# A change to a kernel

A Trainium2 kernel in raw Bass. Each change is traced through the code before it is run; then its result is given, and at the end why.

## The inputs

From the reference program:

~~~python
kernel_name = 'mk_vit_tower_d1_tok_img2048_r4_cd74d9'
~~~

The reference program's inputs, by name, type and shape:

~~~text
x: float32 [16, 256, 64, 2]
L0_tok_log_dt: float32 [256]
L0_tok_B_ri: float32 [256, 64, 2]
L0_tok_inv_A_real: float32 [256, 64]
L0_tok_A_imag: float32 [256, 64]
L0_attn_w_qkv: float32 [512, 1536]
L0_attn_b_qkv: float32 [1536]
L0_attn_pool_q: float32 [4, 512]
L0_attn_w_lm_qkv: float32 [512, 1536]
L0_attn_b_lm_qkv: float32 [1536]
L0_attn_w_lm_out: float32 [512, 512]
L0_attn_b_lm_out: float32 [512]
L0_attn_w_l2t_q: float32 [512, 512]
L0_attn_b_l2t_q: float32 [512]
L0_attn_w_l2t_out: float32 [512, 512]
L0_attn_b_l2t_out: float32 [512]
L0_attn_w_lm_kv: float32 [512, 1024]
L0_attn_b_lm_kv: float32 [1024]
L0_attn_w_out: float32 [512, 512]
L0_attn_b_out: float32 [512]
L0_attn_w_gate: float32 [512, 32]
L0_attn_b_gate: float32 [32]
L0_ffn_w_gate: float32 [2048, 512]
L0_ffn_w_up: float32 [2048, 512]
L0_ffn_w_down: float32 [512, 2048]
~~~

## The kernel

This version passes the check below. Parts that the changes do not touch are left out, as marked.

~~~python
import math
from contextlib import ExitStack, contextmanager
import concourse.bass as bass
import numpy as np
from concourse import mybir
ALU = mybir.AluOpType
ACT = mybir.ActivationFunctionType
AX = mybir.AxisListType
F32 = mybir.dt.float32
BF16 = mybir.dt.bfloat16
FP8 = mybir.dt.float8e4
U32 = mybir.dt.uint32
P = 128
BATCH = 16
TOK = 256
D = 512
NST = 64
# ... lines 18 to 20 left out
S = 64
# ... lines 22 to 24 left out
I = 2048
# ... lines 26 to 33 left out
CONSTS = [("ident", P), ("rope_c", 2 * DH), ("rope_s", 2 * DH), ("par", 2), ("causal", 2 * S), ("headm", 8),
          ("gmask", 2 * NL), ("rvalid", 2), ("lmask", P), ("iota_a", 64), ("iota_b", 8), ("off_r", 1),
# ... lines 36 to 41 left out
NCONST = _o
def shape_constants():
# ... lines 44 to 53 left out
    c["par"] = np.stack([(p // DH) % 2 == 0, (p // DH) % 2 == 1], 1)
# ... lines 55 to 62 left out
    c["iota_a"] = np.tile(np.arange(64), (P, 1))
    c["iota_b"] = np.tile(np.arange(8), (P, 1))
    im = p >= NST
# ... lines 66 to 69 left out
class Steps:
    def __init__(self, eng, sem, per=0, turn=None):
        self.eng, self.sem, self.per, self.turn, self.n = eng, sem, per, turn, 0
    def mark(self, ins):
        ins.then_inc(self.sem, 1)
        self.n += 1
        return self.n
    def wait(self, n):
        self.eng.wait_ge(self.sem, n if self.turn is None else self.turn * self.per + n)
    def __call__(self, ins):
        self.wait(self.mark(ins))
    def end(self):
        assert self.n == self.per, f"steps per turn: {self.n}"
class PerTile:
    def __init__(self, sem, per=1):
        self.sem, self.per = sem, per
    def credit(self, eng):
        eng.sem_inc(self.sem, 2 * self.per)
    def upto(self, t, j=None):
# ... lines 89 to 95 stand in the diff
    ROWS = 65
    NCH = TOK // CH
    ctx = ExitStack()
    with ctx:
        def sb(name, shape, dt=F32):
            return ctx.enter_context(nc.sbuf_tensor(name, shape, dt))
        def sem(name):
            return nc.alloc_semaphore(name)
        cst = K.cst
        xin = sb("tk_xin", [P, 2, BATCH, NST * 2])
        ldt = sb("tk_ldt", [P, 2])
        iar = sb("tk_iar", [P, 2, NST])
        aim = sb("tk_aim", [P, 2, NST])
        bri = sb("tk_bri", [P, 2, NST, 2])
        nat = sb("tk_nat", [P, 28, 2, NST])
        big = sb("tk_big", [P, 2])
        cst64 = sb("tk_c64", [P, 3, TOK])
        par = sb("tk_par", [P, 4, TOK])
        X = sb("tk_x", [P, 2, TOK, BATCH])
        ER = sb("tk_er", [P, TOK, 64])
        W = sb("tk_w", [P, 2, TOK, 8])
        Pb = sb("tk_pb", [P, 2, TOK, 8])
        L = sb("tk_l", [P, 2, 2, CH, P])
        WA, WB = (L[:, k, 0].rearrange("p t (m b) -> p (t m) b", b=8) for k in range(2))
        lead = [cst64[:].rearrange("p q t -> p (q t)").bitcast(BF16).rearrange("p (c e n) -> p c e n", e=2, n=NST),
                bri[:].rearrange("p a n r -> p (a n r)").bitcast(BF16).rearrange("p (c e n) -> p c e n", e=2, n=NST)]
        HEAD = 3 * NCH // 4
        chunks = [slice(0, HEAD), slice(HEAD, NCH)]
        col = nat[:, 16:20].rearrange("p k a n -> p (k a n)").bitcast(BF16).rearrange("p (t a) -> p t a", t=CH)
        neg = iar[:].rearrange("p a n -> p (a n)").bitcast(BF16)[:, 0:P]
        sn = xin[:, 0].rearrange("p c n -> p (c n)").rearrange("p (u t a) -> p u t a", u=2, t=CH)
# ... lines 127 to 132 stand in the diff
        R, hs = (W[:, k].rearrange("p t b -> p (t b)").rearrange("p (u t a) -> p u t a", u=2, t=CH)
                 for k in range(2))
        pw = ctx.enter_context(nc.psum_tensor("tk_ps", [P, 8, 512], F32))
        ps = [pw[:, i] for i in range(8)]
        ps67 = pw[:, 6:8].rearrange("p k n -> p (k n)")
        dup4 = L[:, 0, 0, 0:8].rearrange("p t (q e m) -> p (t q) e m", q=1, e=1).rearrange(
            "p (q a) e m -> p q a (e m)", a=2)
        xdup = ER[:, 0:2 * BATCH * 4].rearrange("p (r a c e) n -> p r a c (e n)", r=2, a=2, c=BATCH)
        def c(name):
            a, b = CAT[name]
            return cst[:, a:b]
        ident = c("ident")
        tau = c("tau")
        s_ld = sem("tk_ld")
        s_x = sem("tk_xld")
        s_xd = sem("tk_xdup")
        s_act = sem("tk_act")
        s_nat = sem("tk_natd")
        s_tr = sem("tk_tr")
        s_par = sem("tk_parc")
        s_xtr = sem("tk_xtr")
        s_ev = sem("tk_ev")
        s_er0 = sem("tk_er0")
        s_er = sem("tk_er1")
        s_wph = sem("tk_wph")
        s_wsn = sem("tk_wsn")
        s_pb = sem("tk_pbd")
        s_lead = sem("tk_lead")
        s_col = sem("tk_col")
# ... lines 162 to 167 stand in the diff
        fr_ready = sem("tk_fr_ready")
        half_ready = sem("tk_half_ready")
        mid_ready = sem("tk_mid_ready")
        tr_ready = sem("tk_tr_ready")
        sin_ready = sem("tk_sin_ready")
        r_ready = sem("tk_r_ready")
        l_ready = sem("tk_l_ready")
        mm_ready = sem("tk_mm_ready")
        hs_ready = sem("tk_hs_ready")
        out_done = [sem(f"tk_out_done{u}") for u in range(2)]
        s_dve = sem("tk_dve")
        block = ctx.enter_context(nc.Block())
        @block.sync
        def _(sp):
            sp.dma_start(cst[:], consts_d).then_inc(s_ld, 16)
            sp.dma_start(ldt[:], A["L0_tok_log_dt"].rearrange("(a p) -> p a", p=P)).then_inc(s_ld, 16)
            sp.dma_start(iar[:], A["L0_tok_inv_A_real"].rearrange("(a p) n -> p a n", p=P)).then_inc(s_ld, 16)
            sp.dma_start(aim[:], A["L0_tok_A_imag"].rearrange("(a p) n -> p a n", p=P)).then_inc(s_ld, 16)
            sp.dma_start(bri[:], A["L0_tok_B_ri"].rearrange("(a p) n r -> p a n r", p=P)).then_inc(s_ld, 16)
            for a in range(2):
                sp.dma_start(xin[:, a], A["x"][:, a * P:(a + 1) * P].rearrange("c p n r -> p c (n r)")
                             ).then_inc(s_x, 16)
            bias, gate0 = A["L0_attn_b_qkv"], 2 * D + D // 2
            sp.dma_start(K.bias_rows[:, 0:gate0], bias[0:gate0].partition_broadcast(P)).then_inc(K.s_bias, 16)
# ... lines 192 to 197 stand in the diff
            sp.wait_ge(s_turnw, 16 * PARTS)
            sp.wait_ge(s_lead, 6)
            for i in range(PARTS):
                for g, some in zip(lead, chunks):
                    for e in range(2):
                        sp.dma_start(g[CH * i:CH * i + CH, :, e],
                                     turn_d[i].rearrange("(c t) n -> t c n", t=CH)[:, some]).then_inc(s_turn, 16)
            for ch in range(NCH):
                sp.wait_ge(hs_ready, ch + 1)
                sp.dma_start(h_d[ch * CH:(ch + 1) * CH].rearrange("t c (b a) -> (c b) t a", a=64), hs[:, ch % 2]
                             ).then_inc(out_done[ch % 2], 16)
            for u in range(2):
                sp.wait_ge(out_done[u], 16 * (NCH // 2))
        @block.scalar
        def _(act):
            act.wait_ge(s_ld, 80)
            act.activation(nat[:, 0, 0, 0:2], ldt[:], ACT.Exp).then_inc(s_act, 1)
            act.activation(nat[:, 1], iar[:], ACT.Exp).then_inc(s_act, 1)
            act.wait_ge(s_nat, 1)
            act.activation(nat[:, 10], nat[:, 9], ACT.Ln).then_inc(s_act, 1)
            act.wait_ge(s_nat, 2)
            act.activation(nat[:, 11], nat[:, 12], ACT.Arctan).then_inc(s_act, 1)
            act.wait_ge(s_x, 32)
            for ri in range(2):
                for a in range(2):
                    src = xin[:, a].rearrange("p c (n r) -> p c n r", r=2)[:, :, :, ri]
# ... lines 224 to 242 stand in the diff
                act.wait_ge(rr_ready, ch + 1)
                act.activation(nb, nf, ACT.Identity, bias=big[:, 1:2]).then_inc(n_ready, 1)
            def sines(ch):
                act.wait_ge(fr_ready, ch + 1)
                if ch >= 2:
                    act.wait_ge(r_ready, ch - 1)
                act.activation(sn[:, ch % 2].rearrange("p t a -> p (t a)"), ps67, ACT.Sin, scale=TWO_PI
                               ).then_inc(sin_ready, 1)
            def turned(ch):
                for k in range(2):
                    act.wait_ge(half_ready, 2 * ch + k + 1)
                    if ch >= 2:
                        act.wait_ge(tr_ready, ch - 1)
                    act.activation(mid[:, ch % 2, 4 * k:4 * k + 4], ps[ch % 2 * 2 + k].rearrange(
                        "p (j q) -> p j q", j=4), ACT.Copy).then_inc(mid_ready, 1)
            def tokens(ch):
                act.wait_ge(tr_ready, ch + 1)
                if ch >= 2:
                    act.wait_ge(out_done[ch % 2], 16 * (ch // 2))
                for k in range(2):
                    ins = act.activation(hs[:, ch % 2, 8 * k:8 * k + 8], ps[4 + k].rearrange(
                        "p (t a) -> p t a", t=8), ACT.Copy)
# ... lines 265 to 269 left out
            for ch in range(NCH):
                if ch + 1 < NCH:
                    sines(ch + 1)
                turned(ch)
                if ch + 2 < NCH:
# ... lines 275 to 277 left out
            tokens(NCH - 1)
        @block.gpsimd
        def _(pool):
            pool.wait_ge(s_parts, PARTS)
            pool.memset(col[64:65], 1.0).then_inc(s_col, 1)
            pool.wait_ge(s_wph, 2)
# ... lines 284 to 288 left out
        def _(dve):
# ... lines 290 to 297 left out
            dt = nat[:, 0, 0, 0:2]
            hdt, ear, zr, zi = nat[:, 0, 1, 0:2], nat[:, 1], nat[:, 3], nat[:, 4]
# ... lines 300 to 302 left out
            mz, pz, zz, dd, nn, rd, x, t1 = (nat[:, k] for k in (5, 6, 7, 8, 13, 14, 15, 16))
# ... lines 304 to 311 left out
            st(dve.tensor_tensor(x, x, zz, ALU.subtract))
            st(dve.reciprocal(rd, dd))
            st(dve.tensor_tensor(nn, nn, rd, ALU.mult))
            dve.tensor_scalar(nat[:, 9], nn, 1e-18, None, ALU.max).then_inc(s_nat, 1)
            ay, ax, mn, mx = (nat[:, k] for k in (17, 18, 19, 20))
# ... lines 317 to 324 left out
            dve.tensor_tensor(nat[:, 12], mn, mx, ALU.mult).then_inc(s_nat, 1)
            c2, gre, gim, t2 = (nat[:, k] for k in (21, 26, 27, 22))
# ... lines 327 to 331 left out
            st(dve.tensor_tensor(t2, bi, mz, ALU.mult))
            st.mark(dve.tensor_tensor(gre, gre, t1, ALU.subtract))
            st(dve.tensor_tensor(gim, gim, t2, ALU.add))
            st.mark(dve.tensor_tensor(gre, gre, c2, ALU.mult))
            st(dve.tensor_tensor(gim, gim, c2, ALU.mult))
            r, u, s1, s2 = (nat[:, k] for k in (24, 25, 23, 2))
            dve.wait_ge(s_act, 4)
            st.mark(dve.tensor_scalar(r, nat[:, 10], 0.5, None, ALU.mult))
            st.mark(dve.tensor_tensor(s1, ay, ax, ALU.is_gt))
            st.mark(dve.tensor_scalar(s2, x, 0.0, None, ALU.is_lt))
            st(dve.tensor_scalar(u, nat[:, 11], 1.0 / (2 * math.pi), None, ALU.mult))
            for sel, turn in ((s1, 0.25), (s2, 0.5)):
                st(dve.tensor_scalar(t1, u, -2.0, turn, ALU.mult, ALU.add))
                st(dve.tensor_tensor(t1, t1, sel, ALU.mult))
                st(dve.tensor_tensor(u, u, t1, ALU.add))
            st(dve.tensor_scalar(t1, zi, 0.0, None, ALU.is_lt))
            st(dve.tensor_scalar(t1, t1, -2.0, 1.0, ALU.mult, ALU.add))
            st(dve.tensor_tensor(u, u, t1, ALU.mult))
            for e in range(2):
# ... lines 351 to 356 stand in the diff
            dve.tensor_copy(part[1], rest).then_inc(s_parts, 1)
            dve.wait_ge(s_parts, 2)
            st(dve.tensor_tensor(rest, rest, part[1], ALU.subtract))
            dve.tensor_copy(part[2], rest).then_inc(s_parts, 1)
            st(dve.tensor_tensor(spread[0:64], c("ident")[0:64, 0:CH], c("ident")[0:64, CH:2 * CH], ALU.add))
            st(dve.tensor_tensor(spread[0:64], spread[0:64], c("ident")[0:64, 2 * CH:3 * CH], ALU.add))
            dve.tensor_tensor(col[0:64], spread[0:64, :, None].to_broadcast([64, CH, 64]),
                              c("iota_a")[0:64, None, :].to_broadcast([64, CH, 64]), ALU.mult).then_inc(s_col, 1)
            dve.tensor_scalar(neg, c("ident"), -1.0, None, ALU.mult).then_inc(s_col, 1)
            st.mark(dve.memset(K.eps[:], EPS_LN))
            st.mark(dve.tensor_copy(K.identb[:], c("ident")))
            for k in range(2):
                dve.wait_ge(s_tr, k + 1)
                dve.tensor_copy(par[:, :, k * P:(k + 1) * P], ps[k].rearrange("p (q t) -> p q t", q=4)
                                ).then_inc(s_par, 1)
            dve.wait_ge(s_par, 2)
            ib = c("iota_b")[:, None, :].to_broadcast([P, TOK, 8])
            c64 = cst64
            st.mark(dve.tensor_scalar(c64[:, 0], par[:, 0], 64.0, None, ALU.mult))
            st.mark(dve.tensor_scalar(c64[:, 1], par[:, 1], 64.0, None, ALU.mult))
            st(dve.tensor_scalar(c64[:, 2], par[:, 1], 64.0, ROUND, ALU.mult, ALU.add))
            dve.tensor_tensor(WA, c64[:, 0, :, None].to_broadcast([P, TOK, 8]), ib, ALU.mult).then_inc(s_wph, 1)
            st(dve.tensor_scalar(c64[:, 2], c64[:, 2], ROUND, None, ALU.subtract))
            st(dve.tensor_tensor(c64[:, 1], c64[:, 1], c64[:, 2], ALU.subtract))
            st(dve.tensor_tensor(WB, c64[:, 1, :, None].to_broadcast([P, TOK, 8]), ib, ALU.mult))
            for w in range(2):
# ... lines 383 to 395 stand in the diff
            st.mark(dve.tensor_tensor(Pb[:, 0], W[:, 0], g_re, ALU.mult))
            st.mark(dve.tensor_tensor(WA, W[:, 1], g_im, ALU.mult))
            st.mark(dve.tensor_tensor(Pb[:, 1], W[:, 1], g_re, ALU.mult))
            st(dve.tensor_tensor(WB, W[:, 0], g_im, ALU.mult))
            st(dve.tensor_tensor(Pb[:, 0], Pb[:, 0], WA, ALU.add))
            dve.tensor_tensor(Pb[:, 1], Pb[:, 1], WB, ALU.subtract).then_inc(s_pb, 1)
            dve.wait_ge(s_pb, 1)
            dve.wait_ge(s_ev, 16)
            for ch in range(NCH):
# ... lines 405 to 417 stand in the diff
            pe.wait_ge(s_nat, 3)
            for a in range(2):
                for q in range(4):
                    ins = pe.transpose(ps[a][:, q * P:(q + 1) * P], dup4[:, q, a], ident)
                ins.then_inc(s_tr, 1)
            for k in range(16):
                ri, q, a = k // 8, k % 4, (k % 8) // 4
                pe.wait_ge(s_xd, ri * 2 + a + 1)
                if k >= 8:
                    pe.wait_ge(s_ev, k - 7)
                elif k >= 6:
                    pe.wait_ge(s_par, k - 5)
                for j in range(4):
                    ins = pe.transpose(ps[(k + 2) % 8][:, j * P:(j + 1) * P], xdup[:, ri, a, 4 * q + j], ident)
                ins.then_inc(s_xtr, 1)
            pe.wait_ge(s_ev, 16)
            pe.wait_ge(s_turn, 64 * PARTS)
            pe.wait_ge(s_lead, 6)
            pe.wait_ge(s_col, 3)
            def turns_of(ch):
                if ch:
                    pe.wait_ge(sin_ready, ch)
                for k in range(2):
                    g = lead[ch // HEAD][0:ROWS, ch % HEAD]
                    ins = pe.matmul(ps[6 + k], g.rearrange("p e n -> p (e n)"),
                                    col[0:ROWS, 8 * k:8 * k + 8].rearrange("p t a -> p (t a)"), start=True, stop=True)
                ins.then_inc(ph_ready, 1)
            def whole_off(ch):
                pe.wait_ge(n_ready, ch + 1)
                for k in range(2):
                    ins = pe.matmul(ps[6 + k], neg, nb[:, 512 * k:512 * k + 512], start=False, stop=True,
                                    skip_group_check=True)
                ins.then_inc(fr_ready, 1)
            def products(ch, b):
                u = ch % 2
                for j in range(4 * b, 4 * b + 4):
                    for k in range(2):
                        for half in range(2):
                            t = 2 * j + half
                            ins = pe.matmul(ps[u * 2 + b][64 * half:64 * half + 64, (j % 4) * P:(j % 4) * P + P],
                                            R[:, u, t], L[:, u, k, t], start=k == 0, stop=k == 1)
                ins.then_inc(half_ready, 1)
            def back(ch):
                pe.wait_ge(mid_ready, 2 * ch + 2)
                if ch:
                    pe.wait_ge(hs_ready, ch)
                for j in range(PAIRS):
# ... lines 465 to 470 stand in the diff
                pe.wait_ge(l_ready, 2 * ch + 2)
                pe.wait_ge(r_ready, ch + 1)
                if ch >= 2:
                    pe.wait_ge(mid_ready, 2 * ch - 2)
                products(ch, 0)
                if ch + 1 < NCH:
                    whole_off(ch + 1)
                products(ch, 1)
                if ch + 2 < NCH:
                    turns_of(ch + 2)
                if ch:
                    back(ch - 1)
            back(NCH - 1)
def three_parts(nc, dve, st, row, parts, tmp):
    st(dve.tensor_copy(parts[0:1, 0], row))
    st(dve.tensor_tensor(tmp, row, parts[0:1, 0], ALU.subtract))
    st(dve.tensor_copy(parts[0:1, 1], tmp))
    st(dve.tensor_tensor(tmp, tmp, parts[0:1, 1], ALU.subtract))
    st(dve.tensor_copy(parts[0:1, 2], tmp))
class PoolAttention:
    def __init__(self, nc, ctx, name):
        def sb(n, shape, dt=F32):
            return ctx.enter_context(nc.sbuf_tensor(f"{name}_{n}", shape, dt))
# ... lines 494 to 517 left out
    def vector_max(self, dve, t, bank):
        dve.wait_ge(self.scores.sem, self.scores.upto(t))
        dve.tensor_reduce(self.nmax[:], bank[:, 0:P].rearrange("p (b s) -> p b s", b=2), AX.X, ALU.max,
                          negate=True).then_inc(self.max.sem, 1)
    def scalar_exp(self, act, t, bank):
        act.wait_ge(self.max.sem, self.max.upto(t))
        for b in range(2):
            ins = act.activation(self.pa[:, b], bank[:, b * S:(b + 1) * S], ACT.Exp, bias=self.nmax[:, b:b + 1],
                                 accum_out=self.sum[:, b:b + 1])
        ins.then_inc(self.exp.sem, 1)
    def vector_norm(self, dve, t, st):
        dve.wait_ge(self.exp.sem, self.exp.upto(t))
        st(dve.reciprocal(self.sum[:], self.sum[:]))
        dve.tensor_tensor(self.pa[:], self.pa[:], self.sum[:, :, None].to_broadcast([P, 2, S]), ALU.mult
# ... lines 532 to 535 left out
    def scalar_copy(self, act, t, bank):
        act.wait_ge(self.ptp.sem, self.ptp.upto(t))
        act.wait_ge(self.sums.sem, self.sums.done(t, 1))
        for b in range(2):
            ins = act.activation(self.pT[b * S:(b + 1) * S, b], bank[b * S:(b + 1) * S, P:2 * P], ACT.Copy)
# ... lines 541 to 547 left out
    def vector_pick(self, dve, t, bank, headm, out):
        dve.wait_ge(self.sums.sem, self.sums.upto(t))
        dve.wait_ge(self.lm.sem, self.lm.done(t, 1))
        dve.tensor_tensor(self.lmx[:].rearrange("p c b h m -> p (c b) h m"),
                          bank[:, 0:256].rearrange("p (c h m) -> p c h m", c=8, h=8),
                          headm[:, None, :, None].to_broadcast([P, 8, 8, M]), ALU.mult).then_inc(self.read.sem, 1)
        dve.wait_ge(self.read.sem, self.read.upto(t))
        for b in range(2):
            ins = dve.tensor_reduce(out(b), self.lmx[:, :, b].rearrange("p c h m -> p c m h"), AX.X, ALU.add)
        ins.then_inc(self.lm.sem, 1)
def attention_local(nc, A, K, h_s, q_s, k_s, v_s, o_s):
    ctx = ExitStack()
    with ctx:
        def sb(name, shape, dt=F32):
            return ctx.enter_context(nc.sbuf_tensor("al_" + name, shape, dt))
        def sem(name):
            return nc.alloc_semaphore("al_" + name)
# ... lines 565 to 604 left out
        ps = ctx.enter_context(nc.psum_tensor("al_ps", [P, 8, 512], F32))
# ... lines 606 to 635 left out
        def weight_sources(n):
            wg_, wu_, wd_ = A["L0_ffn_w_gate"], A["L0_ffn_w_up"], A["L0_ffn_w_down"]
# ... lines 638 to 644 left out
        spread = lambda x: x[:, :, None].to_broadcast([P, 16, QB])
        block = ctx.enter_context(nc.Block())
        @block.sync
        def _(sp):
            for q in (*hx_in, *v_out, *qk_out, *o_out):
                q.credit(sp)
            for T in range(2):
                sp.dma_start(hx[:, T], h_s[T * P:(T + 1) * P, 0]).then_inc(hx_in[T].sem, 16)
            wv = A["L0_attn_w_qkv"].rearrange("(c p) n -> p c n", p=P)
            sp.dma_start(w[:, :, 2 * D:gate0], wv[:, :, 2 * D:gate0]).then_inc(s_w, 16)
            sp.dma_start(w[:, :, gate0 + H:], wv[:, :, gate0:]).then_inc(s_w, 16)
            sp.dma_start(w[:, :, gate0:gate0 + H], A["L0_attn_w_gate"].rearrange("(c p) n -> p c n", p=P)
# ... lines 657 to 659 left out
            for cc in range(KC):
                sp.dma_start(pq[:, cc], A["L0_attn_pool_q"][:, cc * P:(cc + 1) * P].rearrange("m p -> p m")
                             ).then_inc(s_wl, 16)
            def tokens(n, T):
                sp.dma_start(hx[:, T], h_s[T * P:(T + 1) * P, bass.ds(n % BATCH, 1)].rearrange("p a d -> p (a d)")
# ... lines 665 to 672 left out
            for n in (1, 2):
                for T in range(2):
                    sp.wait_ge(xn_r.sem, xn_r.upto((n - 1) * 2 + T))
                    sp.dma_start(hx[:, T], h_s[T * P:(T + 1) * P, n]).then_inc(hx_in[T].sem, 16)
            def element(i, last=False):
                for T in range(2):
                    t = i * 2 + T
                    row = lambda x: x[bass.ds(t, 1)].rearrange("a p d -> (a p) d")
                    if last and T == 1:
                        sp.wait_ge(q_p.sem, q_p.upto(t))
                        bias = A["L0_attn_b_lm_qkv"]
                        sp.dma_start(K.weights(0, 3 * D), A["L0_attn_w_lm_qkv"].rearrange("(c p) n -> p c n", p=P)
# ... lines 685 to 696 left out
                    elif T == 0:
# ... lines 698 to 717 left out
        def _(pool):
# ... lines 719 to 735 left out
            def rounded(n, units, ls):
                pool.wait_ge(we_r.sem, we_r.upto(n))
                for u in units:
                    ls(pool.tensor_tensor(qv[:, u], qv[:, u], qe[:, u], ALU.add))
                    ls(pool.tensor_tensor(qv[:, u], qv[:, u], qe[:, u], ALU.subtract))
# ... lines 741 to 762 left out
        def _(act):
# ... lines 764 to 768 left out
            def turned(t, T):
                act.wait_ge(xt_p.sem, xt_p.upto(t))
                act.activation(xT[:, T].rearrange("p c t -> p (c t)"), ps[:, 6], ACT.Copy).then_inc(xT_r.sem, 1)
# ... lines 772 to 775 left out
            def values(t, i, T):
                act.wait_ge(vg_a.sem, vg_a.upto(t))
                act.wait_ge(v_out[T].sem, v_out[T].done(i, 1))
                act.activation(v[:, T, 0:half], ps[:, 2, 0:half], ACT.Copy)
# ... lines 780 to 782 left out
                act.activation(v[:, T, half:], ps[:, 3, 0:half], ACT.Copy).then_inc(vs_r.sem, 1)
            def paired_values(t, T):
                act.wait_ge(vs_r.sem, vs_r.upto(t))
                vx = v[:, T].rearrange("p (c g r d) -> p g c r d", c=KC, g=4, r=2)
                for b in range(2):
                    for r in range(2):
                        ins = act.activation(vbd[r * S:(r + 1) * S, T, b, :, :, r, 0:DH],
                                             vx[b * S:(b + 1) * S, :, :, r], ACT.Copy)
                ins.then_inc(v_r.sem, 1)
            def key_bias():
                act.activation(ps[:, 5], bias_rows[:, D:2 * D], ACT.Copy).then_inc(bk_r.sem, 1)
            def query_bias():
                act.activation(ps[:, 4], bias_rows[:, 0:D], ACT.Copy).then_inc(bq_r.sem, 1)
            def value_bias():
                act.activation(ps[:, 2, 0:half + H], bias_rows[:, 2 * D:gate0 + H], ACT.Copy)
                act.activation(ps[:, 3, 0:half], bias_rows[:, gate0 + H:], ACT.Copy).then_inc(bv_r.sem, 1)
# ... lines 799 to 814 left out
            def element(i, last=False):
                for T in range(2):
# ... lines 817 to 820 left out
                    act.activation(kT[:, T].rearrange("p c t -> p (c t)"), ps[:, 5], ACT.Copy).then_inc(kT_r.sem, 1)
                    act.wait_ge(s_p.sem, s_p.done(t, 1))
                    for r in range(2):
                        ins = act.activation(kbd[:, :, :, r].rearrange("p c b s -> p (c b) s"),
                                             ps[:, 5].rearrange("p (c s) -> p c s", s=S), ACT.Copy,
# ... lines 826 to 828 left out
                    act.activation(qT[:, T].rearrange("p c t -> p (c t)"), ps[:, 4], ACT.Copy).then_inc(qT_r.sem, 1)
# ... lines 830 to 845 left out
                    for g in range(2):
                        act.wait_ge(sub_r.sem, sub_r.upto(t, g + 1))
                        act.activation(p[:, g], p[:, g], ACT.Exp).then_inc(exp_r.sem, 1)
                    act.wait_ge(mx_r.sem, mx_r.upto(t))
                    act.wait_ge(pt_p.sem, pt_p.done(t, 1))
                    for g in (2, 3):
                        for hd in range(8):
                            ins = act.activation(p[:, g, hd * S:(hd + 1) * S], ps[:, g, hd * S:(hd + 1) * S], ACT.Exp,
# ... lines 854 to 856 left out
                    for g in range(4):
                        act.wait_ge(pt_p.sem, pt_p.upto(t, g + 1))
                        act.activation(pT[:, g], ps[:, g], ACT.Copy).then_inc(pt_a.sem, 1)
# ... lines 860 to 866 left out
        def _(dve):
            st = Steps(dve, s_dset)
            cm = c("causal").rearrange("p (u s) -> p u s", u=2)
            st.mark(dve.tensor_copy(caus[:, 0], cm[:, 0, None, :].to_broadcast([P, 8, S])))
# ... lines 871 to 884 left out
            def rope(t, T, part):
# ... lines 886 to 892 left out
                dve.tensor_tensor(r1[:, heads], x, rc[:, None, :].to_broadcast([P, H, DH]), ALU.mult)
                for e in range(2):
                    ins = dve.tensor_tensor(r2[:, heads, e::2], x[:, :, 1 - e::2],
                                            rs[:, None, e::2].to_broadcast([P, H, DH // 2]), ALU.mult)
# ... lines 897 to 923 left out
            dve.tensor_copy(caus[:, 1], cm[:, 1, None, :].to_broadcast([P, 8, S])).then_inc(s_caus, 1)
            dve.wait_ge(s_wl, 16 * 4)
            st.mark(dve.tensor_scalar(kpar[:], c("par"), SCALE, None, ALU.mult))
            st(dve.tensor_tensor(pqs[:], pq[:, :, None, :].to_broadcast([P, KC, 8, M]),
                                 c("headm")[:, None, :, None].to_broadcast([P, KC, 8, M]), ALU.mult))
# ... lines 929 to 934 left out
            def element(i, last=False):
                ls = Steps(dve, s_d, 32, i)
                for T in range(2):
# ... lines 938 to 941 left out
                    elif not last:
# ... lines 943 to 945 left out
                    dve.tensor_reduce(mx[:], ps[:, 0:4].rearrange("p b (h s) -> p (b h) s", s=S), AX.X, ALU.max,
# ... lines 947 to 949 left out
                    for g in range(2):
                        dve.tensor_tensor(p[:, g].rearrange("p (h s) -> p h s", s=S),
                                          ps[:, g].rearrange("p (h s) -> p h s", s=S),
                                          mx[:, 8 * g:8 * g + 8, None].to_broadcast([P, 8, S]), ALU.add
# ... lines 954 to 973 left out
                    for g in range(4):
                        k0 = 4 * (g % 2)
                        ins = dve.tensor_tensor(
# ... lines 977 to 979 left out
                            .to_broadcast([P, KC, 2, DH]), ALU.mult)
# ... lines 981 to 1092 left out
def landmark_attention(nc, A, K, k_s, v_s):
    ctx = ExitStack()
    with ctx:
        def sb(name, shape, dt=F32):
            return ctx.enter_context(nc.sbuf_tensor("la_" + name, shape, dt))
        def sem(name):
            return nc.alloc_semaphore("la_" + name)
# ... lines 1100 to 1115 left out
        ps = ctx.enter_context(nc.psum_tensor("la_ps", [P, 8, 512], F32))
# ... lines 1117 to 1123 left out
        def _(sp):
            sp.dma_start(wo[:], A["L0_attn_w_lm_out"].rearrange("(c p) n -> p c n", p=P)).then_inc(s_w2, 16)
            sp.dma_start(bo[:], A["L0_attn_b_lm_out"].rearrange("(c p) -> p c", p=P)).then_inc(s_w2, 16)
            sp.dma_start(wq[:], A["L0_attn_w_l2t_q"].rearrange("(c p) n -> p c n", p=P)).then_inc(s_w2, 16)
            sp.dma_start(bq[:], A["L0_attn_b_l2t_q"].rearrange("(c p) -> p c", p=P)).then_inc(s_w2, 16)
# ... lines 1129 to 1133 left out
            bias = A["L0_attn_b_lm_kv"]
            sp.dma_start(K.weights(0, D), A["L0_attn_w_l2t_out"].rearrange("(c p) n -> p c n", p=P)
                         ).then_inc(K.s_lk, 16)
            sp.dma_start(K.weights(D, 2 * D), A["L0_attn_w_lm_kv"].rearrange("(c p) n -> p c n", p=P)
                         ).then_inc(K.s_lk, 16)
            sp.dma_start(K.lk_b[:, 0:KC], A["L0_attn_b_l2t_out"].rearrange("(c p) -> p c", p=P)).then_inc(K.s_lk, 16)
# ... lines 1140 to 1142 left out
        def _(act):
# ... lines 1144 to 1147 left out
            def exp(n):
                for g in range(4):
                    act.wait_ge(s_sub, 4 * n + g + 1)
                    act.activation(p[:, n % 2, g], p[:, n % 2, g], ACT.Exp).then_inc(s_exp, 1)
            exp(0)
            for n in range(4):
                for g in range(4):
                    act.wait_ge(s_pt, 4 * n + g + 1)
                    act.activation(pT[:, n % 2, g], ps[:, 4 * (n % 2) + g], ACT.Copy).then_inc(s_pta, 1)
                if n < 3:
                    exp(n + 1)
            for R in range(2):
                act.wait_ge(s_lot, R + 1)
                act.activation(loT[:, :, R * P:(R + 1) * P], ps[:, R].rearrange("p (c t) -> p c t", c=KC), ACT.Copy
                               ).then_inc(s_lotc, 1)
        @block.vector
        def _(dve):
            dve.tensor_scalar(kpar[:], c("par"), SCALE, None, ALU.mult).then_inc(s_set, 1)
            dve.tensor_copy(mask[:], c("lmask")[:, None, :].to_broadcast([P, 4, P])).then_inc(s_set, 1)
# ... lines 1167 to 1179 left out
            def maxima(n):
                u = n % 2
                dve.wait_ge(s_s, n + 1)
                dve.tensor_reduce(mx[:, u], ps[:, 4 * u:4 * u + 4].rearrange("p b (h s) -> p (b h) s", s=P),
                                  AX.X, ALU.max).then_inc(s_mx, 1)
# ... lines 1185 to 1187 left out
                for g in range(4):
                    dve.tensor_tensor(p[:, u, g].rearrange("p (h s) -> p h s", s=P),
                                      ps[:, 4 * u + g].rearrange("p (h s) -> p h s", s=P),
                                      mx[:, u, 4 * g:4 * g + 4, None].to_broadcast([P, 4, P]), ALU.subtract
                                      ).then_inc(s_sub, 1)
            def outputs(n):
# ... lines 1194 to 1199 left out
                for g in range(4):
                    ins = dve.tensor_tensor(
                        lo[:, R].rearrange("p (c g r d) -> p g c r d", c=KC, g=4, r=2)[:, g, 2 * hf:2 * hf + 2],
                        pv[:, g, :, :, 0:DH], rd[:, g, :, :, None].to_broadcast([P, 2, 2, DH]), ALU.mult)
# ... lines 1204 to 1291 left out
def landmarks_from_tokens(nc, K, k_s, v_s):
    ctx = ExitStack()
    with ctx:
        def sb(name, shape, dt=F32):
            return ctx.enter_context(nc.sbuf_tensor("lt_" + name, shape, dt))
        def sem(name):
            return nc.alloc_semaphore("lt_" + name)
# ... lines 1299 to 1307 left out
        ps = ctx.enter_context(nc.psum_tensor("lt_ps", [P, 7, 512], F32))
# ... lines 1309 to 1329 left out
        def _(act):
            act.wait_ge(s_zero, 1)
            def exp(i):
# ... lines 1333 to 1336 left out
                for y in range(Y):
                    ins = act.activation(pa[:, u, y], scores_b(u)[:, y * S:(y + 1) * S], ACT.Exp,
                                         bias=nmax[:, u, y:y + 1], accum_out=tot[:, u, y:y + 1])
                ins.then_inc(s_exp, 1)
            def copy(i):
# ... lines 1342 to 1345 left out
                for b in range(2):
                    ins = act.activation(pT[b * S:(b + 1) * S, u, :, b],
                                         trans_b(u)[b * S:(b + 1) * S, 0:2 * P].rearrange("p (t n) -> p t n", t=2),
                                         ACT.Copy)
# ... lines 1350 to 1356 left out
        def _(dve):
            def queries(i):
# ... lines 1359 to 1361 left out
                dve.tensor_tensor(ql[:, u].rearrange("p c y (h m) -> p (c y) h m", m=M),
                                  K.l2qT[:, i].rearrange("p c (y m) -> p (c y) m", m=M)[:, :, None, :]
                                  .to_broadcast([P, KC * Y, 8, M]),
                                  c("headm")[:, None, :, None].to_broadcast([P, KC * Y, 8, M]), ALU.mult
                                  ).then_inc(s_ql, 1)
            def maximum(i):
                u = i % 2
                dve.wait_ge(s_sc, i + 1)
                dve.tensor_reduce(nmax[:, u], scores_b(u)[:, 0:Y * S].rearrange("p (y s) -> p y s", s=S), AX.X,
                                  ALU.max, negate=True).then_inc(s_max, 1)
            def norm(i):
# ... lines 1373 to 1376 left out
                dve.tensor_tensor(pa[:, u], pa[:, u], tot[:, u, :, None].to_broadcast([P, Y, S]), ALU.mult
                                  ).then_inc(s_norm, 1)
            def pick(i):
# ... lines 1380 to 1383 left out
                dve.tensor_tensor(lmx[:].rearrange("p x m h -> p x h m"),
                                  sums_b(u).rearrange("p (x h m) -> p x h m", h=8, m=M),
                                  c("headm")[:, None, :, None].to_broadcast([P, KC * Y, 8, M]), ALU.mult
                                  ).then_inc(s_lmx, 1)
                dve.wait_ge(s_lmx, i + 1)
                dve.tensor_reduce(K.roT[:, :, i * NL:(i + 1) * NL],
                                  lmx[:].rearrange("p (c y) m h -> p c (y m) h", c=KC), AX.X, ALU.add
# ... lines 1391 to 1453 left out
def landmark_keys(nc, A, K, gv_s):
    ctx = ExitStack()
    with ctx:
        def sb(name, shape, dt=F32):
            return ctx.enter_context(nc.sbuf_tensor("lk_" + name, shape, dt))
        def sem(name):
            return nc.alloc_semaphore("lk_" + name)
# ... lines 1461 to 1463 left out
        ps = ctx.enter_context(nc.psum_tensor("lk_ps", [P, 8, 512], F32))
# ... lines 1465 to 1506 left out
def block_exponents(eng, st, x, ebits, inv, back, inv_offset, back_offset):
    lo, hi = 3 << 23, 249 << 23
    st(eng.tensor_reduce(ebits.bitcast(F32), x, AX.X, ALU.max, apply_absolute_value=True))
# ... lines 1510 to 1522 left out
def attention_global(nc, A, K, ctx, ps, h_s, q_s, o_s, gv_s, h1_s):
    def sb(name, shape, dt=F32):
        return ctx.enter_context(nc.sbuf_tensor("ag_" + name, shape, dt))
    def sem(name):
        return nc.alloc_semaphore("ag_" + name)
# ... lines 1528 to 1560 left out
    def sync(sp):
# ... lines 1562 to 1578 left out
        def residual(i):
            if i >= 2:
                sp.wait_ge(h1_t, 2 * i - 2)
            sp.dma_start(h[:, i % 2], h_s[:, i].rearrange("(b p) d -> p b d", p=P)).then_inc(h_in[i % 2], 16)
# ... lines 1583 to 1595 left out
        sp.dma_start(w[:], A["L0_attn_w_out"].rearrange("(c p) n -> p c n", p=P)).then_inc(s_w, 16)
        sp.dma_start(b_rows[:], A["L0_attn_b_out"].partition_broadcast(P)).then_inc(s_b, 16)
# ... lines 1598 to 1618 left out
    def gpsimd(pool):
        def scaled(i):
            pool.wait_ge(ex_r, i + 1)
            pool.tensor_tensor(xv[:].rearrange("p t (k s) -> p (t k) s", s=QB),
                               xn[:].rearrange("p t (k s) -> p (t k) s", s=QB),
                               inv[:, :, None].to_broadcast([P, 32, QB]), ALU.mult).then_inc(xv_r, 1)
# ... lines 1625 to 1640 left out
        def quantized(i):
# ... lines 1642 to 1644 left out
            pool.tensor_tensor(xq[:].rearrange("p t (k s) -> p (t k) s", s=QB),
                               x8[:].rearrange("p t (k s) -> p (t k) s", s=QB),
                               back[:, :, None].to_broadcast([P, 32, QB]), ALU.mult).then_inc(xq_r, 1)
# ... lines 1648 to 1658 left out
    def scalar(act):
        def keys(i):
            if i:
                act.wait_ge(s_p, i)
            for n in range(8):
                ins = act.activation(gkbd[:, :, n], K.gkT[:, :, i * NL:(i + 1) * NL], ACT.Copy,
                                     scale=c("headm")[:, n:n + 1])
            ins.then_inc(gbk_r, 1)
        def values(i):
# ... lines 1668 to 1671 left out
            for n in range(8):
                ins = act.activation(gvbd[:, :, n], rows[:, :, n], ACT.Copy, scale=c("headm")[:, n:n + 1])
            ins.then_inc(gbd_r, 1)
        def exp(i):
            act.wait_ge(sub_r, i + 1)
            act.activation(p[:], p[:], ACT.Exp).then_inc(exp_r, 1)
        def probs(i):
# ... lines 1679 to 1681 left out
            act.activation(pT[:].rearrange("p b c t -> p b (c t)"), ps[:, 2:4], ACT.Copy).then_inc(pt_r, 1)
        def rows(i):
# ... lines 1684 to 1686 left out
            act.activation(aT[:].rearrange("p b c t -> p b (c t)"), ps[:, 4:6], ACT.Copy).then_inc(at_r, 1)
# ... lines 1688 to 1694 left out
        def bias(i, T):
# ... lines 1696 to 1701 left out
            act.activation(ps[:, op_bank[T]], b_rows[:], ACT.Copy).then_inc(bias_r, 1)
        def masked(i):
            if i:
                act.wait_ge(sub_r, i)
            for T in range(2):
                ins = act.activation(ps[:, T].rearrange("p (h l) -> p h l", l=NL),
                                     c("gmask")[:, None, T * NL:(T + 1) * NL].to_broadcast([P, H, NL]), ACT.Copy)
# ... lines 1709 to 1732 left out
    def vector(dve):
        st = Steps(dve, s_set)
# ... lines 1735 to 1737 left out
        def softmax(i):
            dve.wait_ge(s_p, i + 1)
            s3 = ps[:, 0:2].rearrange("p b (h l) -> p (b h) l", l=NL)
            ls(dve.tensor_reduce(mx[:], s3, AX.X, ALU.max))
            ls(dve.tensor_tensor(mx[:].rearrange("p (b h) -> p b h", b=2), mx[:].rearrange(
                "p (b h) -> p b h", b=2), c("rvalid")[:, :, None].to_broadcast([P, 2, H]), ALU.mult))
            if i:
                dve.wait_ge(pt_p, i)
            dve.tensor_tensor(p[:].rearrange("p b (h l) -> p (b h) l", l=NL), s3,
                              mx[:, :, None].to_broadcast([P, 2 * H, NL]), ALU.subtract).then_inc(sub_r, 1)
        def sums(i):
            dve.wait_ge(exp_r, i + 1)
            ls(dve.tensor_reduce(sm[:], p[:].rearrange("p b (h l) -> p (b h) l", l=NL), AX.X, ALU.add))
# ... lines 1751 to 1757 left out
        def gated(i):
# ... lines 1759 to 1762 left out
            dve.tensor_tensor(a2[:].rearrange("p b (h d) -> p (b h) d", d=DH),
                              ps[:, 4:6].rearrange("p b (h d) -> p (b h) d", d=DH),
                              sg[:, :, None].to_broadcast([P, 2 * H, DH]), ALU.mult).then_inc(a2_r, 1)
# ... lines 1766 to 1787 left out
        def block_maxima(i):
            dve.wait_ge(xn_r, i + 1)
            ls(dve.tensor_reduce(eb[:].bitcast(F32), blocks(xn[:]), AX.X, ALU.max, apply_absolute_value=True))
# ... lines 1791 to 1890 left out
def ffn(nc, K, ctx, ps, attended, h1_s, out):
    def sb(name, shape, dt=F32):
        return ctx.enter_context(nc.sbuf_tensor("ff_" + name, shape, dt))
# ... lines 1894 to 1953 left out
    def scalar(act, tail):
# ... lines 1955 to 1962 left out
        def residual(i, T):
            act.wait_ge(h1_in[T].sem, h1_in[T].upto(i))
            act.wait_ge(y_r.sem, y_r.done(i * 2 + T, 2))
            act.activation(acc[T], h1[:, T], ACT.Copy).then_inc(res_r.sem, 1)
        def result(i, T):
# ... lines 1968 to 1970 left out
            act.activation(y[:, T], acc[T], ACT.Copy).then_inc(y_r.sem, 1)
# ... lines 1972 to 1983 left out
    def gpsimd(pool, tail):
        zq_r.credit(pool)
        for i in range(BATCH):
            for j in range(NU):
# ... lines 1988 to 1991 left out
                pool.tensor_tensor(zq[:, u].rearrange("p (k s) -> p k s", s=QB),
                                   z8[:, u].rearrange("p (k s) -> p k s", s=QB),
                                   back[:, u, :, None].to_broadcast([P, NB, QB]), ALU.mult
# ... lines 1995 to 1997 left out
    def vector(dve, tail):
        for q in (z_r, z8_r):
            q.credit(dve)
        def unit(i, j, ls):
# ... lines 2002 to 2010 left out
            ls(dve.tensor_tensor(b3_(zv[:]), b3_(z[:, u]), inv[:, :, None].to_broadcast([P, NB, QB]),
# ... lines 2012 to 2024 left out
    def tensor(pe):
# ... lines 2026 to 2055 left out
        def element(i, first=False, last=False):
            for j in range(NU):
# ... lines 2058 to 2065 left out
                elif not first:
# ... lines 2067 to 2091 left out
    def c(self, name):
        a, b = CAT[name]
        return self.cst[:, a:b]
# ... lines 2095 to 2108 left out
    before = nc.snapshot_sems()
# ... lines 2110 to 2116 left out
def attention_and_ffn(nc, A, K, h_s, q_s, o_s, gv_s, h1_s, out):
    last = BATCH - 1
    with ExitStack() as ctx:
        ps = ctx.enter_context(nc.psum_tensor("af_ps", [P, 8, 512], F32))
        attended = attention_global(nc, A, K, ctx, ps, h_s, q_s, o_s, gv_s, h1_s)
# ... lines 2122 to 2138 left out
            def tail(j):
                if j == 0:
                    block_maxima(last)
                    exponents(last)
                else:
                    quantized(last)
            vector(dve, tail)
        @block.tensor
        def _(pe):
            attended.tensor(pe)
            tensor(pe)
def build(nc, A, consts_d, out):
    def scratch(name, shape, dt=F32):
        return nc.dram_tensor(name, shape, dt, kind="Internal").ap()
    NT = 2 * BATCH
    h_s = scratch("h_s", (TOK, BATCH, D))
    q_s, k_s, v_s = (scratch(n, (NT, P, D)) for n in ("q_s", "k_s", "v_s"))
    o_s = scratch("o_s", (NT, P, D + H))
    with ExitStack() as ctx:
# ... lines 2158 to 2164 stand in the diff
            K.shared_weights(nc, landmarks)
            with phase(nc):
                attention_local(nc, A, K, h_s, q_s, k_s, v_s, o_s)
            K.early(nc, landmarks)
            with phase(nc):
                landmark_attention(nc, A, K, k_s, v_s)
            with phase(nc):
                landmarks_from_tokens(nc, K, k_s, v_s)
            with phase(nc):
                landmark_keys(nc, A, K, gv_s)
        h1_s = scratch("h1_s", (NT, P, D))
        with nc.sbuf_tensor("xqT", [P, KC, NT * P], BF16) as K.xqT:
            with phase(nc):
                attention_and_ffn(nc, A, K, h_s, q_s, o_s, gv_s, h1_s, out)
_INS = ['x', 'L0_tok_log_dt', 'L0_tok_B_ri', 'L0_tok_inv_A_real', 'L0_tok_A_imag', 'L0_attn_w_qkv',
        'L0_attn_b_qkv', 'L0_attn_pool_q', 'L0_attn_w_lm_qkv', 'L0_attn_b_lm_qkv', 'L0_attn_w_lm_out',
        'L0_attn_b_lm_out', 'L0_attn_w_l2t_q', 'L0_attn_b_l2t_q', 'L0_attn_w_l2t_out', 'L0_attn_b_l2t_out',
        'L0_attn_w_lm_kv', 'L0_attn_b_lm_kv', 'L0_attn_w_out', 'L0_attn_b_out', 'L0_attn_w_gate',
        'L0_attn_b_gate', 'L0_ffn_w_gate', 'L0_ffn_w_up', 'L0_ffn_w_down']
_OUTS = [((BATCH, TOK, D), 'float32')]
def kernel(**inputs):
# ... lines 2186 to 2196 left out
    consts_d = nc.dram_tensor("in_constants_dram", (P, NCONST), _mybir.dt.float32, kind="ExternalInput").ap()
# ... lines 2198 to 2201 left out
    build(nc, args, consts_d, outs[0])
# ... lines 2203 to 2205 left out
~~~

## The check

Each version is built for the chip and then run in the instruction-level simulator with its race detector on. The run must end, and the outputs must be finite and agree with the reference within bounds. A version can fail by a data race, a semaphore race, a deadlock, NaN or inf, wrong values, a read of memory that it has not written, or a refusal by the build. The simulator fills memory that was never written with NaN and refuses most reads of bytes that still belong to an earlier tile.

## Change 1, to the kernel above

~~~diff
--- before.py
+++ after.py
@@ -89,7 +89,7 @@
         return t * self.per + (2 * self.per + (self.per if j is None else j))
     def done(self, t, back):
         return t * self.per + (3 - back) * self.per
-def tokenizer(nc, A, K, consts_d, h_d, turn_d):
+def tokenizer(nc, A, K, consts_d, h_d, turn_d, rate_d):
     CH = 16
     PAIRS = CH // 2
     PARTS = 3
@@ -127,6 +127,10 @@
         nf = xin[:, 1, 0:8].rearrange("p c n -> p (c n)")
         nb = xin[:, 1, 8:12].rearrange("p c n -> p (c n)").bitcast(BF16)
         spread = aim[:, 0, 0:CH]
+        rate = L[:, 1, 1].rearrange("p t m -> p (t m)")[:, 0:NCH * NST].bitcast(BF16).rearrange(
+            "p (c e n) -> p c e n", e=2, n=NST)
+        rpart = [nat[:, 17 + i].rearrange("p a n -> p (a n)")[:, 0:NST].bitcast(BF16).rearrange(
+            "p (a n) -> p a n", a=2) for i in (-4, -3, -2)]
         part = [nat[:, 20 + i].rearrange("p a n -> p (a n)")[:, 0:NST].bitcast(BF16).rearrange(
             "p (a n) -> p a n", a=2) for i in range(PARTS)]
         mid = nat[:, 0:16].rearrange("p k a n -> p (k a n)").rearrange("p (u j q) -> p u j q", u=2, j=PAIRS)
@@ -162,6 +166,10 @@
         s_parts = sem("tk_parts")
         s_turnw = sem("tk_turnw")
         s_turn = sem("tk_turn")
+        s_rparts = sem("tk_rparts")
+        s_ratew = sem("tk_ratew")
+        s_rate = sem("tk_rate")
+        s_wa = sem("tk_wad")
         ph_ready = sem("tk_ph_ready")
         rr_ready = sem("tk_rr_ready")
         n_ready = sem("tk_n_ready")
@@ -192,6 +200,14 @@
             sp.dma_start(K.bias_rows[:, gate0 + H:], bias[gate0:].partition_broadcast(P)).then_inc(K.s_bias, 16)
             sp.dma_start(K.bias_rows[:, gate0:gate0 + H], A["L0_attn_b_gate"].partition_broadcast(P)
                          ).then_inc(K.s_bias, 16)
+            sp.wait_ge(s_rparts, PARTS)
+            for i in range(PARTS):
+                sp.dma_start(rate_d[i].rearrange("(a p) n -> p a n", p=P), rpart[i]).then_inc(s_ratew, 16)
+            sp.wait_ge(s_ratew, 16 * PARTS)
+            for i in range(PARTS):
+                for e in range(2):
+                    sp.dma_start(rate[CH * i:CH * i + CH, :, e], rate_d[i].rearrange("(c t) n -> t c n", t=CH)
+                                 ).then_inc(s_rate, 16)
             sp.wait_ge(s_parts, PARTS)
             for i in range(PARTS):
                 sp.dma_start(turn_d[i].rearrange("(a p) n -> p a n", p=P), part[i]).then_inc(s_turnw, 16)
@@ -224,19 +240,24 @@
                     for e in range(2):
                         ins = act.activation(xdup[:, ri, a, :, e * NST:(e + 1) * NST], src, ACT.Copy)
                     ins.then_inc(s_xd, 1)
-            for k in range(16):
-                ri, q, a = k // 8, k % 4, (k % 8) // 4
-                act.wait_ge(s_xtr, k + 1)
-                act.activation(X[:, ri, a * P:(a + 1) * P, 4 * q:4 * q + 4],
-                               ps[(k + 2) % 8].rearrange("p (q t) -> p t q", q=4), ACT.Copy).then_inc(s_ev, 1)
+            def turned_x(ks):
+                for k in ks:
+                    ri, q, a = k // 8, k % 4, (k % 8) // 4
+                    act.wait_ge(s_xtr, k + 1)
+                    act.activation(X[:, ri, a * P:(a + 1) * P, 4 * q:4 * q + 4],
+                                   ps[(k + 2) % 8].rearrange("p (q t) -> p t q", q=4), ACT.Copy).then_inc(s_ev, 1)
+            turned_x(range(8))
+            act.wait_ge(s_wph, 1)
+            act.activation(WA, WA, ACT.Exp).then_inc(s_wa, 1)
+            turned_x(range(8, 16))
             for w in range(2):
                 act.wait_ge(s_wph, 2 + w)
                 act.activation(W[:, w], W[:, w], ACT.Sin, scale=-TWO_PI, bias=tau[:, 1 + w:2 + w]).then_inc(s_wsn, 1)
-            act.wait_ge(s_wph, 1)
-            act.activation(WA, WA, ACT.Exp).then_inc(s_wsn, 1)
-            for k in range(8):
+            for k in range(NCH):
                 act.wait_ge(s_er0, k + 1)
-                act.activation(ER[:, 32 * k:32 * k + 32], ER[:, 32 * k:32 * k + 32], ACT.Exp).then_inc(s_er, 1)
+                act.activation(ER[:, CH * k:CH * k + CH].rearrange("p t a -> p (t a)"),
+                               pw[:, 2 * (k % 3):2 * (k % 3) + 2].rearrange("p k n -> p (k n)"), ACT.Exp
+                               ).then_inc(s_er, 1)
             def rounded(ch):
                 act.wait_ge(ph_ready, ch + 1)
                 act.activation(nf, ps67, ACT.Identity, bias=big[:, 0:1]).then_inc(rr_ready, 1)
@@ -351,6 +372,15 @@
                 ins = dve.tensor_copy(dup4[:, :, :, e * NST:(e + 1) * NST], nat[:, 24:28])
             ins.then_inc(s_nat, 1)
             rest = nat[:, 23]
+            dve.tensor_copy(rpart[0], r).then_inc(s_rparts, 1)
+            dve.wait_ge(s_rparts, 1)
+            st(dve.tensor_tensor(rest, r, rpart[0], ALU.subtract))
+            dve.tensor_copy(rpart[1], rest).then_inc(s_rparts, 1)
+            dve.wait_ge(s_rparts, 2)
+            st(dve.tensor_tensor(rest, rest, rpart[1], ALU.subtract))
+            ins = dve.tensor_copy(rpart[2], rest)
+            ins.then_inc(s_rparts, 1)
+            dve.wait_ge(s_rparts, 3)
             dve.tensor_copy(part[0], u).then_inc(s_parts, 1)
             dve.wait_ge(s_parts, 1)
             st(dve.tensor_tensor(rest, u, part[0], ALU.subtract))
@@ -383,13 +413,9 @@
                 st(dve.tensor_scalar(W[:, w], WB, c("off_w")[:, w:w + 1], ROUND, ALU.add, ALU.add))
                 dve.scalar_tensor_tensor(W[:, w], W[:, w], ROUND, WB, ALU.subtract, ALU.subtract
                                          ).then_inc(s_wph, 1)
-            dve.wait_ge(s_xtr, 16)
-            for k in range(8):
-                t0 = 32 * k
-                dve.tensor_tensor(ER[:, t0:t0 + 32], par[:, 0, t0:t0 + 32, None].to_broadcast([P, 32, 64]),
-                                  c("iota_a")[:, None, :].to_broadcast([P, 32, 64]), ALU.mult).then_inc(s_er0, 1)
-            dve.wait_ge(s_wsn, 3)
+            dve.wait_ge(s_wa, 1)
             for w in range(2):
+                dve.wait_ge(s_wsn, w + 1)
                 st(dve.tensor_tensor(W[:, w], W[:, w], WA, ALU.mult))
             g_re = par[:, 2, :, None].to_broadcast([P, TOK, 8])
             g_im = par[:, 3, :, None].to_broadcast([P, TOK, 8])
@@ -405,13 +431,15 @@
                 t0, u = ch * CH, ch % 2
                 if ch >= 2:
                     dve.wait_ge(half_ready, 2 * ch - 2)
+                elif ch == 1:
+                    dve.wait_ge(s_er0, NCH)
                 for k in range(2):
                     dve.tensor_tensor(L[:, u, k].rearrange("p t (c b) -> p t c b", b=8),
                                       X[:, k, t0:t0 + CH, :, None].to_broadcast([P, CH, BATCH, 8]),
                                       Pb[:, k, t0:t0 + CH, None, :].to_broadcast([P, CH, BATCH, 8]), ALU.mult
                                       ).then_inc(l_ready, 1)
                 dve.wait_ge(sin_ready, ch + 1)
-                dve.wait_ge(s_er, ch // 2 + 1)
+                dve.wait_ge(s_er, ch + 1)
                 dve.tensor_tensor(R[:, u], sn[:, u], ER[:, t0:t0 + CH], ALU.mult).then_inc(r_ready, 1)
         @block.tensor
         def _(pe):
@@ -465,6 +493,15 @@
                     ins = pe.transpose(ps[4 + j // 4][:, (j % 4) * P:(j % 4) * P + P], mid[:, ch % 2, j], ident)
                 ins.then_inc(tr_ready, 1)
             turns_of(0)
+            pe.wait_ge(s_rate, 32 * PARTS)
+            for ch in range(NCH):
+                if ch >= 3:
+                    pe.wait_ge(s_er, ch - 2)
+                for k in range(2):
+                    ins = pe.matmul(ps[2 * (ch % 3) + k], rate[0:PARTS * CH, ch].rearrange("p e n -> p (e n)"),
+                                    col[0:PARTS * CH, 8 * k:8 * k + 8].rearrange("p t a -> p (t a)"),
+                                    start=True, stop=True)
+                ins.then_inc(s_er0, 1)
             whole_off(0)
             turns_of(1)
             for ch in range(NCH):
@@ -2158,7 +2195,8 @@
         ctx.enter_context(nc.allow_non_contiguous_dma(reason="a few thousand scalars of parameters"))
         K = Kept(nc, ctx)
         with phase(nc):
-            tokenizer(nc, A, K, consts_d, h_s, scratch("turn_s", [3, 2 * P, NST], BF16))
+            tokenizer(nc, A, K, consts_d, h_s, scratch("turn_s", [3, 2 * P, NST], BF16),
+                      scratch("rate_s", [3, 2 * P, NST], BF16))
         K.stages(nc, ctx)
         gv_s = scratch("gv_s", (ROWS, D))
         with ExitStack() as landmarks:
~~~

### Trace

1. The diff, hunk by hunk.
   - `tokenizer` gains `rate_d`.
   - New views: `rate` in `L[:, 1, 1]`, and `rpart` in `nat` 13, 14, 15 (17−4, 17−3, 17−2).
   - New semaphores: `s_rparts`, `s_ratew`, `s_rate`, `s_wa`.
   - SP stores `rpart` to `rate_d` and loads it back into `rate`, before the turn traffic.
   - ACT splits the 16 X evacuations into 8 and 8 with the WA exponential between. The ER exponential becomes 16 trips reading PSUM banks 0..5.
   - DVE splits `r` into three bf16 parts. It loses the `s_xtr` wait and the ER products, and waits on `s_wa` and on `s_wsn` one at a time.
   - DVE at `ch == 1` waits for `s_er0` at NCH. Its `s_er` wait becomes `ch + 1`.
   - PE gains 16 pairs of matmuls into banks 0..5.
   - `build` adds the DRAM scratch `rate_s`, [3, 256, 64] bf16.

2. Shapes. CH is 16 and NCH is 16. `L[:, 1, 1]` holds 16*128 = 2048 fp32. The first 16*64 = 1024 of them become 2048 bf16, which is c=16, e=2, n=64. Each `rpart` takes 64 fp32, or 128 bf16, as (2, 64), matching `r`. No SBUF is added. WA is `L[:, 0, 0]`, WB is `L[:, 1, 0]`, and dup4 lies in `L[:, 0, 0]`, so none of them meets `rate`.

3. Does `rpart` overwrite live data? `nat` 13, 14 and 15 are `nn`, `rd` and `x`. The last printed reader of `nn` writes `nat[:, 9]` and raises `s_nat`; ACT's Ln waits for that, and DVE later waits `s_act` 4. `rd` is read by an `st` that was awaited. `x` is read by the `s2` mark, and the following `st` on `u` waits past that mark. All reads are over.

4. Is `rest` safe as scratch? `nat[:, 23]` was `s1`, whose reads in the `sel` loop are awaited by `st`. The sequence is: copy `rpart[0]`, wait 1, subtract with `st`, copy `rpart[1]`, wait 2, subtract with `st`, copy `rpart[2]`, wait 3. The Trainium skill's vector-engine page warns that the drain does not secure a same-engine read after write; every such dependence here has a semaphore wait. The later `rest` write for `u` follows `dve.wait_ge(s_rparts, 3)`, so it cannot pass the last copy. `r` itself was awaited through the `st` on `u`, whose count is above the mark on `r`.

5. SP trips. `s_rparts` reaches 3, three stores raise `s_ratew` to 48, and SP waits for 48 before the first load. Six loads raise `s_rate` by 96; PE waits `32 * PARTS` = 96. Both shared counts are awaited only at their totals, so partial DMA increments cannot satisfy them. The destination `rate[16i:16i+16, :, e]` is [16, 16, 64], with partitions in dim 0 only; the source is `(c t) n -> t c n`, the same shape. Rows 0..47, all c and both e are written.

6. Could SP now block? It waits on DVE's `s_rparts`, then `s_parts`, which DVE raises next without any wait on SP in between. `s_lead` comes from hidden pool lines after `pool.wait_ge(s_wph, 2)`; DVE raises that value after `s_par` 2, which depends only on PE transposes needing `s_nat` 3. `s_turn` still totals 3*2*2*16 = 192 = 64*PARTS. No cycle.

7. ACT's new order. After X trips 0..7, ACT waits `s_wph` 1. DVE gets there through `s_par` 2. PE trips 6 and 7 wait for `s_par` 1 and 2, and DVE awaits only `s_tr`, already raised. Trips 8..15 on PE need `s_ev` 1..8, already given. No cycle. After `s_wph` 1 DVE works on c64, WB and W, and touches WA again only behind `s_wa` 1. W is scaled behind `s_wsn` 1 and then 2, and `s_wsn` now ends at 2, agreeing with the waits.

8. The removed `s_xtr` 16 wait protected `xdup`, which shares ER[:, 0:128]. ER is now written first by ACT behind `s_er0` 1. PE raises that after `pe.wait_ge(s_ev, 16)`, and each evacuation follows `s_xtr`. All transposes of `xdup` are finished by then. X for DVE keeps `s_ev` 16.

9. Values of the PE product. `spread` has a one at row k, column k mod 16, for k < 48, so `col[k, t, a]` is a where t = k mod 16. Row 16i+t of `rate` chunk ch is part i of token 16ch+t. The output at (e n, t, a) is a times the sum of the three parts of `r`: the former `par[:, 0] * iota_a`. Three bf16 parts keep about fp32 precision, and a ≤ 63 is exact in bf16. Operands are 48 rows from partition 0, with 128 columns stationary and 512 moving, and each output is one bank. `col` is covered by `s_col` 3, awaited before.

10. PSUM trips. ch 0, 1, 2 take banks 0-1, 2-3, 4-5. ch 3 reuses 0-1 after `s_er` 1, ch 8 reuses 4-5 after `s_er` 6 (trip 5), and ch 15 reuses 0-1 after `s_er` 13 (trip 12). ACT trip k reads banks `2 * (k % 3)` and the next, 1024 values, into 16*64 of ER. Earlier users of banks 0..5 ended with `s_ev` 16 and `s_par` 2.

11. Does the last ER read collide with `products(0, 0)` in bank 0? ER trip 15 sits in banks 0-1, yet DVE's `r_ready` 1 explicitly asks only for `s_er` 1. PE first passes `whole_off(0)`, which waits `n_ready` 1. That increment belongs to an ACT instruction inside `rounded`, defined and so called only after the ER loop. The Trainium skill's tensor-engine page gives ACT as strict FIFO, and the PSUM page puts an attached increment at instruction completion. `sin_ready` 1, which `r_ready` also needs, is likewise from a later ACT instruction. Hence trip 15 has finished; the same covers banks 2..5.

12. Does the accumulation in banks 6-7 survive? `turns_of(0)` writes them with `start=True`, and `whole_off(0)` adds with `start=False`. The new starts lie in banks 0..5, and a first matmul clears only its own bank's bits, so the phases accumulate properly.

13. `rate` against L. DVE at ch 0 writes `L[:, 0]` only. At ch 1 it writes `L[:, 1]` behind `s_er0` 16, the full count of PE readers. At ch 3 `half_ready` 4 orders it. Deadlock at ch 1? PE needs only `s_er` up to 13 from ACT, and ACT's ER loop needs only PE; `n_ready` for chunk 0 needs no DVE. It closes.

14. `mid` covers `nat` 0..15, so ACT overwrites `rpart`. ACT waits `half_ready`, which PE raises after `s_rate` 96, itself issued after `s_ratew` 48. The store reads are complete. ER use in R at ch waits `s_er` ch+1, ending at 16, matching 16 increments.

15. Weighing: no fault found. The riskiest access is the matmul into bank 0 after ER trip 15; `pe.wait_ge(n_ready, ch + 1)` in `whole_off(0)` closes it through ACT's order. Second is L chunk 1 over `rate`, closed by `dve.wait_ge(s_er0, NCH)`. The call lines for `rounded` and `sines` are left out but can only follow the ER loop. The forecast is a pass.

Verdict before the run: it passes the check (chance of passing: 88 in 100).

### Result

The version passed the check.

## Why change 1 passed

A near version failed with a data race:

~~~text
RaceCondition: Single-core race (core 0)
WRITE(tk_l) without proper synchronization with prior op READ(tk_l) which is PE instruction #76, but this WRITE is only synchronized with PE instructions through #72.
Prior Instruction I-841 :  PE Matmult out=[dt.float32@tk_ps_set+512:[[4096, 128], [1, 512]]] in=[dt.bfloat16@tk_nat_set+4608:[[7168, 48], [1, 512]], dt.bfloat16@tk_l_set+4096:[[16384, 48], [1, 128]]] start_tensor_calc=True stop_tensor_calc=True tile_size=(64, 128) tile_position=(0, 0)  update:S[tk_er0]++1
[cut]
~~~

From that version to this one:

~~~diff
--- before.py
+++ after.py
@@ -128,5 +128,5 @@
         nb = xin[:, 1, 8:12].rearrange("p c n -> p (c n)").bitcast(BF16)
         spread = aim[:, 0, 0:CH]
-        rate = L[:, 0, 1].rearrange("p t m -> p (t m)")[:, 0:NCH * NST].bitcast(BF16).rearrange(
+        rate = L[:, 1, 1].rearrange("p t m -> p (t m)")[:, 0:NCH * NST].bitcast(BF16).rearrange(
             "p (c e n) -> p c e n", e=2, n=NST)
         rpart = [nat[:, 17 + i].rearrange("p a n -> p (a n)")[:, 0:NST].bitcast(BF16).rearrange(
@@ -432,4 +432,6 @@
                 if ch >= 2:
                     dve.wait_ge(half_ready, 2 * ch - 2)
+                elif ch == 1:
+                    dve.wait_ge(s_er0, NCH)
                 for k in range(2):
                     dve.tensor_tensor(L[:, u, k].rearrange("p t (c b) -> p t c b", b=8),
~~~

The riskiest access is PE reading `rate`, which borrows space in `L`, while DVE refills `L`. In the near version `rate` lay in `L[:, 0, 1]`, which DVE writes at ch 0, k 1.

By the code, DVE's last PE-related knowledge before that write is `dve.wait_ge(s_ev, 16)`. That covers the 8 + 64 = 72 transposes, matching "only synchronized with PE instructions through #72". Two matmuls of `turns_of(0)` follow, then the two of rate chunk 0, so #76 is chunk 0, k 1. The message's output offset 512 is bank 1, and its `tk_l` offset of 4096 bf16 elements is the start of `L[:, 0, 1]`.

The passing version puts `rate` in `L[:, 1, 1]`, first written by DVE at ch 1 behind `dve.wait_ge(s_er0, NCH)`, the full 16 increments. The deciding rule comes from the message and the code: a write must be ordered after every earlier read of those bytes.

The move may do the work alone. At ch 0 DVE already waits `sin_ready` 1, whose ACT instruction waits `fr_ready` 1, issued by PE after all rate matmuls. The move without the extra wait is not run.

On a chip. No chip run of this version is shown, and a pass in the simulator leaves that open.

The trace in hindsight. The forecast was right. Step 13 decided it: "DVE at ch 0 writes `L[:, 0]` only", and ch 1 waits for `s_er0` 16. Step 11 closed the bank reuse and step 14 the `rpart` bytes under `mid`. Recounted: 96 for `s_rate`, 192 for `s_turn`, `s_er` 13 at trip 15, `half_ready` 4 at ch 3. One remark in step 15 is partly false: it says the call lines for `sines` are left out, but `sines(ch + 1)` is printed in ACT's last loop; its conclusion that the calls follow the ER loop stands. Step 15 ranked the `rate` bytes second, behind bank 0, while the near version failed on `rate`. Steps 3, 6 and 11 lean partly on left-out lines: other readers of `x`, the pool's `s_lead` increments, and where `rounded` is called. The pass settles those doubts in the simulator only. The steps did not notice that `sin_ready` 1 already orders the ch 1 write.

To carry over. When a change parks a matmul operand in a buffer that another engine will refill, find that engine's first write to those exact bytes and count which reader instructions its earlier waits cover.
